# Chained spatial, neighbour and channel attention with Hartley-domain enhancement, four images

A Trainium2 kernel in raw Bass, and a series of changes to it. Each change is traced through the code, then its result is given.

The kernel takes four images of 128 channels by 1024 positions through chained attention blocks, then applies a frequency-domain correction to all four. Each compute engine walks the same schedule of named steps in three phases: the first block for image 0, a steady phase that runs the first block of image `a` beside the later blocks of image `b = a - 1`, and a last phase for image 3. TensorE writes most matmul results into two PSUM tiles used in turn, while `acc0` and `acc1` collect the attention sums. Each use of a tile in these phases is announced on `tile_full` and returned on `tile_free`, with counts computed from the step's position by `slot` and `used`. Named semaphores, many of them counted per image, order the other buffers among the DMA queue, TensorE, ScalarE, VectorE and GPSIMD.

## The inputs

The reference program's inputs, by name, type and shape:

~~~text
x: float32 [4, 128, 32, 32]
L0_conv_w_conv: float32 [64, 128]
L0_conv_w_gap: float32 [128, 128]
L1_conv_q_w: float32 [16, 128]
L1_conv_q_b: float32 [16]
L1_conv_q_g: float32 [16]
L1_conv_q_beta: float32 [16]
L1_conv_q_mean: float32 [16]
L1_conv_q_var: float32 [16]
L1_conv_k_w: float32 [16, 128]
L1_conv_k_b: float32 [16]
L1_conv_k_g: float32 [16]
L1_conv_k_beta: float32 [16]
L1_conv_k_mean: float32 [16]
L1_conv_k_var: float32 [16]
L1_conv_v_w: float32 [128, 128]
L1_conv_v_b: float32 [128]
L1_conv_v_g: float32 [128]
L1_conv_v_beta: float32 [128]
L1_conv_v_mean: float32 [128]
L1_conv_v_var: float32 [128]
L1_conv_gamma: float32 [1]
L2_conv_wa: float32 [16, 128]
L2_conv_ga: float32 [16]
L2_conv_ba: float32 [16]
L2_conv_ma: float32 [16]
L2_conv_va: float32 [16]
L2_conv_ws: float32 [16, 128]
L2_conv_gs: float32 [16]
L2_conv_bs: float32 [16]
L2_conv_ms: float32 [16]
L2_conv_vs: float32 [16]
L2_conv_gama: float32 [1]
L3_conv_w_in: float32 [16, 128]
L3_conv_w_out: float32 [128, 16]
~~~

## The kernel

This version passes the check below. Parts that the changes do not touch are left out, as marked.

~~~python
from contextlib import ExitStack
import numpy as np
import concourse.bass as bass
from concourse import mybir
ALU = mybir.AluOpType
ACT = mybir.ActivationFunctionType
AX = mybir.AxisListType
F32 = mybir.dt.float32
F32R = mybir.dt.float32r
BF16 = mybir.dt.bfloat16
P = 128
B, C, H, W = 4, 128, 32, 32
N = H * W
HALF = N // 2
CH = N // P
POOL = 8
HID = C // 8
G = 32
KS3 = 3 * G
WIN = P + 2 * W
WPAD = 256
M = 16
BM = B * M
NBINS = 90
EPS = 1e-5
Q, K, A_, S_, V = range(5)
RING = 3
L0_HEAD = [("split", 0), ("gap", 0), ("gate", 0), ("val0", 0)]
def l0_chunk(i):
    s = [("gram", i)]
    if i >= 1:
        s += [("norm0", i - 1), ("mix", i - 1)]
    return s
L0_CHUNKS = [l0_chunk(i) for i in range(CH)]
L0_TAIL = [("norm0", CH - 1), ("mix", CH - 1), ("x1", 0)]
L0_ALL = L0_HEAD + sum(L0_CHUNKS, []) + L0_TAIL
SCORES = [[("score", i)] for i in range(CH)]
ATTEND = [[("scoreT", j)] + ([("attend", j - 1)] if j else []) for j in range(CH)]
L1_HEAD = [("qproj", 0), ("kproj", 0), ("val1", 0)]
L2_HEAD = [("aproj", 0), ("sproj", 0), ("x2T", 0)]
L2_MID = [[("near", 0)], [("near", 1)], [("chan", 0)], [("shift2", 0)], [("chanT", 0)],
          [("nearT", 0)], [("nearT", 1)], [("join", 0)]]
L2_TAIL = [("x3", 0), ("xproj", 0)]
L12_ALL = (L1_HEAD + sum(SCORES, []) + [("shift1", 0)] + sum(ATTEND, [])
           + [("attend", CH - 1), ("x2", 0)] + L2_HEAD + sum(L2_MID, []) + L2_TAIL)
def steady():
    s = L1_HEAD + L0_HEAD
    for i in range(CH):
        s = s + SCORES[i] + (L0_CHUNKS[i // 2] if i % 2 == 0 else [])
    s = s + [("shift1", 0)] + L0_CHUNKS[4]
    for j in range(CH):
        s = s + ATTEND[j]
    s = s + [("attend", CH - 1), ("x2", 0)] + L0_CHUNKS[5] + L2_HEAD
    rest = [[("near", 0), ("near", 1)], [("chan", 0)], L0_CHUNKS[6], [("shift2", 0), ("chanT", 0)],
            L0_CHUNKS[7], [("nearT", 0), ("nearT", 1)], L0_TAIL[:2], [("join", 0)], L0_TAIL[2:], L2_TAIL]
    return s + sum(rest, [])
STEADY = steady()
USES_TILE = {"gap", "gate", "val0", "gram", "qproj", "kproj", "val1", "score", "shift1", "scoreT",
             "aproj", "sproj", "x2T", "near", "chan", "shift2", "chanT", "nearT", "xproj"}
def tiles_of(schedule):
    return {s: n for n, s in enumerate(x for x in schedule if x[0] in USES_TILE)}
T_FIRST, T_STEADY, T_LAST = tiles_of(L0_ALL), tiles_of(STEADY), tiles_of(L12_ALL)
class Phase:
    def __init__(self, schedule, tiles, a, b, base, turn, per_turn):
        self.schedule, self.tiles, self.a, self.b = schedule, tiles, a, b
        self.base, self.turn, self.per_turn = base, turn, per_turn
    def slot(self, step):
        return (self.base + self.tiles[step]) % 2
    def used(self, step):
        return self.turn * (self.per_turn // 2) + (self.base + self.tiles[step]) // 2
def phases(engine):
    n1, n2 = len(T_FIRST), len(T_STEADY)
    assert n2 % 2 == 0
    yield Phase(L0_ALL, T_FIRST, 0, None, 0, 0, 0)
    if UNROLL:
        for t in range(B - 1):
            yield Phase(STEADY, T_STEADY, t + 1, t, n1, t, n2)
    else:
        with engine.Fori(0, B - 1) as t:
            yield Phase(STEADY, T_STEADY, t + 1, t, n1, t, n2)
    yield Phase(L12_ALL, T_LAST, None, B - 1, n1 + n2 * (B - 1), 0, 0)
UNROLL = True
def conv_seq(nc, x, rows_w, rows_p, scal, wg_t, w_conv, win_t, wout_t, ident_in, near_in, chain_in,
             flip_in, cas_in, bins_in, region_in, gains_in, out):
    with ExitStack() as ctx:
        def sb(name, shape, dt=F32):
            return ctx.enter_context(nc.sbuf_tensor(name, shape, dt))
        def sem(name):
            return ctx.enter_context(nc.semaphore(name))
        tile = [ctx.enter_context(nc.psum_tensor(f"tile{i}", [P, N], F32)) for i in range(2)]
        acc0 = ctx.enter_context(nc.psum_tensor("acc0", [P, N], F32))
        acc1 = ctx.enter_context(nc.psum_tensor("acc1", [P, N], F32))
# ... lines 93 to 118 left out
        dev = sb("dev", [P, 5])
        dev2 = sb("dev2", [P, 5])
        dev3 = sb("dev3", [P, 5])
        bias = sb("bias", [P, 5])
        vb = sb("vb", [P, 1])
        keep = sb("keep", [P, 1])
        rws = sb("rws", [P, 5, P])
        wT = sb("wT", [P, 5, P])
        xin = sb("xin", [P, B, N])
        xh = sb("xh", [P, N], F32R)
        xl = sb("xl", [P, N], F32R)
        pooled = sb("pooled", [P, POOL * POOL])
        gapT = sb("gapT", [POOL * POOL, P])
# ... lines 132 to 185 left out
        gain = sb("gain", [P, CH, B])
        coef = sb("coef", [P, CH, BM])
        xe = zneg[0:BM, :]
        yout = x3
        tile_full = [sem(f"tile_full{i}") for i in range(2)]
        tile_free = [sem(f"tile_free{i}") for i in range(2)]
        names = """x_first_in x_rest_in weights_in const_in cas_in std_ready small_dve bias_ready wfold_ready wT_full wT_ready
            masks_ready diag_zero
            xh_ready xl_ready pooled_ready gapT_ready gate_h_ready gate_ready v0_ready
            nmax0_ready e0_ready rec0_ready v0n_ready e0_used acc0_full x1_ready
            full_ready hi_ready q_ready k_ready v1_ready nmax1_ready sum1_ready log1_ready shf_ready shf_h_ready diag_ready
            qs2_ready e1_ready e1_used acc1_full x2_ready a_ready s_ready
            x2T_ready nmaxc_ready ec_ready recc_ready ecn_ready ecT_ready e2_ready xkeep_ready
# ... lines 199 to 201 left out
            y_full y_ready out_written""".split()
        s = {n: sem(n) for n in names}
        block = ctx.enter_context(nc.Block())
        @block.sync
        def _(sp):
            for b in range(B):
                sp.dma_start(xin[:, b, :], x[b]).then_inc(s["x_rest_in" if b else "x_first_in"], 16)
                if b == 0:
                    for dst, src in ((ident, ident_in), (wgT, wg_t), (wc, w_conv), (rp, rows_p), (rw, rows_w),
                                     (sc, scal)):
                        sp.dma_start(dst[:], src).then_inc(s["weights_in"], 16)
            for dst, src in ((near, near_in), (chain, chain_in), (winT, win_t)):
                sp.dma_start(dst[:], src).then_inc(s["const_in"], 16)
            for dst, src in ((woutT, wout_t), (flip, flip_in), (bins, bins_in), (region, region_in),
                             (gains, gains_in)):
                sp.dma_start(dst[:], src).then_inc(s["cas_in"], 16)
            for j in range(CH):
                sp.dma_start(cas[:, j, :], cas_in[:, j, :]).then_inc(s["cas_in"], 16)
            for b in range(B):
                sp.wait_ge(s["y_ready"], b + 1)
                sp.dma_start(out[b], yout[:, b, :]).then_inc(s["out_written"], 16)
            sp.wait_ge(s["out_written"], 16 * B)
        @block.tensor
        def _(pe):
            def mm(o, lhsT, rhs, start, stop, skip=False):
                return nc.tensor.matmul(o, lhsT, rhs, start=start, stop=stop, skip_group_check=skip)
            pe.wait_ge(s["weights_in"], 16 * 6)
            pe.wait_ge(s["wfold_ready"], 5)
            for k in range(5):
                bank = acc1 if k < 4 else acc0
                last = nc.tensor.transpose(bank[:, (k % 4) * P:(k % 4 + 1) * P], rws[:, k, :], ident[:])
            last.then_inc(s["wT_full"], 1)
            pe.wait_ge(s["wT_ready"], 2)
            for ph in phases(pe):
                a, b = ph.a, ph.b
                def begin(step):
                    pe.wait_ge(tile_free[ph.slot(step)], ph.used(step))
                    return tile[ph.slot(step)]
                def end(step, ins):
                    ins.then_inc(tile_full[ph.slot(step)], 1)
                for step in ph.schedule:
                    name, i = step
# ... lines 244 to 248 left out
                    elif name == "gate":
                        pe.wait_ge(s["gapT_ready"], a + 1)
                        t = begin(step)
                        end(step, mm(t[:, 0:P], wc[:], gapT[:], True, True))
                    elif name == "val0":
                        pe.wait_ge(s["gate_ready"], a + 1)
                        pe.wait_ge(s["xl_ready"], a + 1)
                        t = begin(step)
# ... lines 257 to 382 left out
                    elif name == "xproj":
                        pe.wait_ge(s["x3s_ready"], b + 1)
                        pe.wait_ge(s["const_in"], 16 * 3)
                        t = begin(step)
                        x3v = x3s[:].rearrange("p (r j) -> p j r", j=CH)
                        for u in range(CH):
                            last = mm(t[:, u * M:(u + 1) * M], x3v[:, u], winT[:], True, True)
                        end(step, last)
            pe.wait_ge(s["cas_in"], 16 * (5 + CH))
            pe.wait_ge(s["xp_ready"], B)
            casv = cas[:].rearrange("p u (r j) -> p u j r", j=CH)
            for j in range(CH):
# ... lines 395 to 427 left out
        def _(act):
            act.wait_ge(s["small_dve"], 1)
            nc.scalar.activation(std[:], var[:], ACT.Sqrt).then_inc(s["std_ready"], 1)
            act.wait_ge(s["wT_full"], 1)
            nc.scalar.activation(wT[:, 0:4, :], acc1[:, 0:4 * P].rearrange("p (k c) -> p k c", k=4),
                                 ACT.Copy).then_inc(s["wT_ready"], 1)
            nc.scalar.activation(wT[:, 4, :], acc0[:, 0:P], ACT.Copy).then_inc(s["wT_ready"], 1)
            for ph in phases(act):
                a, b = ph.a, ph.b
                def take(step):
                    act.wait_ge(tile_full[ph.slot(step)], ph.used(step) + 1)
                    return tile[ph.slot(step)]
                def free(step, ins):
                    ins.then_inc(tile_free[ph.slot(step)], 1)
                for step in ph.schedule:
                    name, i = step
                    if name == "gap":
                        t = take(step)
                        nc.scalar.activation(gapT[:], t[0:POOL * POOL, 0:P], ACT.Relu,
                                             scale=float(POOL * POOL) / N).then_inc(s["gapT_ready"], 1)
                        act.wait_ge(s["gapT_ready"], a + 1)
                        act.sem_inc(tile_free[ph.slot(step)], 1)
                    elif name == "gate":
                        t = take(step)
                        nc.scalar.activation(gate_h[:], t[:, 0:P], ACT.Copy).then_inc(s["gate_h_ready"], 1)
                    elif name == "val0":
                        t = take(step)
                        if True:
                            act.wait_ge(s["v0n_ready"], a * CH)
                        nc.scalar.activation(v0[:].rearrange("p u c -> p (u c)"), t[:, :],
                                             ACT.Copy).then_inc(s["v0_ready"], 1)
                        act.wait_ge(s["v0_ready"], a + 1)
                        act.sem_inc(tile_free[ph.slot(step)], 1)
                    elif name == "gram":
                        t = take(step)
                        act.wait_ge(s["nmax0_ready"], a * CH + i + 1)
                        if not (isinstance(a, int) and a == 0 and i < RING):
                            act.wait_ge(s["e0_used"], a * CH + i - RING + 1)
                        nc.scalar.activation(e0[:, i % RING, :], t[:, :], ACT.Exp, bias=nmax0[:, i:i + 1],
                                             accum_out=sum0[:, i:i + 1]).then_inc(s["e0_ready"], 1)
                        act.wait_ge(s["e0_ready"], a * CH + i + 1)
                        act.sem_inc(tile_free[ph.slot(step)], 1)
                    elif name in ("qproj", "kproj"):
                        k = Q if name == "qproj" else K
                        t = take(step)
                        act.wait_ge(s["bias_ready"], 2)
                        if k == Q:
                            act.wait_ge(s["qs2_ready"], 2 * b)
                        nc.scalar.activation((qs if k == Q else ks)[:], t[0:KS3, :], ACT.Identity,
                                             bias=bias[0:KS3, k:k + 1]).then_inc(s["hi_ready"], 1)
                    elif name in ("aproj", "sproj"):
                        k = A_ if name == "aproj" else S_
                        t = take(step)
                        if k == A_:
                            act.wait_ge(s["e1_ready"], (b + 1) * CH)
                        nc.scalar.activation((qs if k == A_ else ks)[:], t[0:KS3, :], ACT.Relu,
                                             bias=bias[0:KS3, k:k + 1]).then_inc(s["hi_ready"], 1)
                    elif name == "val1":
                        t = take(step)
                        act.wait_ge(s["e1_used"], b * CH)
                        nc.scalar.activation(v1[:].rearrange("p u c -> p (u c)"), t[:, :],
                                             ACT.Copy).then_inc(s["v1_ready"], 1)
                        act.wait_ge(s["v1_ready"], b + 1)
                        act.sem_inc(tile_free[ph.slot(step)], 1)
                    elif name == "score":
                        t = take(step)
                        act.wait_ge(s["nmax1_ready"], b * (CH + 2) + i + 1)
                        nc.scalar.activation(junk[:], t[:, :], ACT.Exp, bias=nmax1[:, i:i + 1],
                                             accum_out=sum1[:, i:i + 1]).then_inc(s["sum1_ready"], 1)
                        act.wait_ge(s["sum1_ready"], b * 2 * CH + i + 1)
                        act.sem_inc(tile_free[ph.slot(step)], 1)
                    elif name in ("shift1", "shift2"):
                        r = 1 if name == "shift1" else 2
                        act.wait_ge(s["sum1_ready"], b * 2 * CH + CH * r)
                        nc.scalar.activation(log1[:], sum1[:], ACT.Ln).then_inc(s["log1_ready"], 1)
                    elif name == "scoreT":
                        t = take(step)
                        if not (isinstance(b, int) and b == 0 and i < RING):
                            act.wait_ge(s["e1_used"], b * CH + i - RING + 1)
                        nc.scalar.activation(e1[:, i % RING, :], t[:, :], ACT.Exp).then_inc(s["e1_ready"], 1)
                        act.wait_ge(s["e1_ready"], b * CH + i + 1)
                        act.sem_inc(tile_free[ph.slot(step)], 1)
                    elif name == "x2T":
                        t = take(step)
                        act.wait_ge(s["acc1_full"], b)
                        nc.scalar.activation(x2T[:].rearrange("p u c -> p (u c)"), t[:, :],
                                             ACT.Copy).then_inc(s["x2T_ready"], 1)
                        act.wait_ge(s["x2T_ready"], b + 1)
                        act.sem_inc(tile_free[ph.slot(step)], 1)
                    elif name == "chan":
                        t = take(step)
                        act.wait_ge(s["nmaxc_ready"], b + 1)
                        nc.scalar.activation(ec[:], t[:, 0:P], ACT.Exp, bias=nmaxc[:], accum_out=sumc[:]
                                             ).then_inc(s["ec_ready"], 1)
                        act.wait_ge(s["ec_ready"], b + 1)
                        act.sem_inc(tile_free[ph.slot(step)], 1)
                    elif name == "chanT":
                        t = take(step)
                        nc.scalar.activation(ecT[:], t[:, 0:P], ACT.Copy).then_inc(s["ecT_ready"], 1)
                        act.wait_ge(s["ecT_ready"], b + 1)
                        act.sem_inc(tile_free[ph.slot(step)], 1)
                    elif name == "near":
                        t = take(step)
                        act.wait_ge(s["nmax1_ready"], b * (CH + 2) + CH + i + 1)
                        if i == 0:
                            act.wait_ge(s["shf_ready"], 2 * b + 1)
                        for u in range(4 * i, 4 * i + 4):
                            nc.scalar.activation(junk[:, (u % 4) * WPAD:(u % 4) * WPAD + WIN], t[:, (u % 4) * WPAD:(u % 4) * WPAD + WIN], ACT.Exp,
                                                 bias=nmax1[:, u:u + 1], accum_out=sum1[:, u:u + 1]
                                                 ).then_inc(s["sum1_ready"], 1)
                        act.wait_ge(s["sum1_ready"], b * 2 * CH + CH + 4 * i + 4)
                        act.sem_inc(tile_free[ph.slot(step)], 1)
                    elif name == "nearT":
                        t = take(step)
                        tv = t[:, :].rearrange("p (u w) -> p u w", w=WPAD)[:, :, 0:WIN]
                        nc.scalar.activation(e2[:, 4 * i:4 * i + 4, :], tv, ACT.Exp).then_inc(s["e2_ready"], 1)
                        act.wait_ge(s["e2_ready"], 2 * b + i + 1)
                        act.sem_inc(tile_free[ph.slot(step)], 1)
                    elif name == "x3":
                        act.wait_ge(s["zneg_ready"], b + 1)
                        nc.scalar.activation(zexp[:], zneg[:], ACT.Exp).then_inc(s["zexp_ready"], 1)
            act.wait_ge(s["hart_full"], 1)
            nc.scalar.activation(power[:].rearrange("p j m -> p (j m)"), acc0[:, 0:HALF],
                                 ACT.Square).then_inc(s["power_ready"], 1)
            nc.scalar.activation(hart[:].rearrange("p j m -> p (j m)"), acc0[:, 0:HALF],
                                 ACT.Copy).then_inc(s["hart_ready"], 1)
            act.wait_ge(s["both_ready"], 1)
            nc.scalar.activation(mag[:], both[:], ACT.Sqrt, scale=0.5).then_inc(s["mag_ready"], 1)
            act.wait_ge(s["selT_full"], 1)
            nc.scalar.activation(selT[:], acc1[0:NBINS, HALF:HALF + B], ACT.Copy).then_inc(s["selT_ready"], 1)
# ... lines 558 to 560 left out
        def _(dve):
            vec = nc.vector
            par = [rp[:, :, i] for i in range(6)]
            dve.wait_ge(s["weights_in"], 16 * 6)
            vec.tensor_scalar(var[:], par[4], EPS, None, ALU.add).then_inc(s["small_dve"], 1)
            dve.wait_ge(s["std_ready"], 1)
            small = [1]
            def link(ins):
                small[0] += 1
                ins.then_inc(s["small_dve"], 1)
                dve.wait_ge(s["small_dve"], small[0])
            link(vec.reciprocal(rstd[:], std[:]))
            link(vec.tensor_tensor(nwt[:], rstd[:], rstd[:], ALU.mult))
# ... lines 574 to 578 left out
            link(vec.tensor_tensor(dev2[:], dev[:], scale[:], ALU.mult))
            link(vec.tensor_tensor(dev3[:], dev2[:], par[2], ALU.add))
            vec.tensor_tensor(bias[:], dev3[:], par[5], ALU.add).then_inc(s["bias_ready"], 1)
            link(vec.tensor_tensor(scale[:, V:V + 1], scale[:, V:V + 1], sc[:, 0:1], ALU.mult))
            link(vec.tensor_tensor(vb[:], dev3[:, V:V + 1], sc[:, 0:1], ALU.mult))
            link(vec.tensor_scalar(keep[:], sc[:, 1:2], -1.0, 1.0, ALU.mult, ALU.add))
            for k in range(5):
                vec.tensor_scalar(rws[:, k, :], rw[:, k, :], scale[:, k:k + 1], None,
                                  ALU.mult).then_inc(s["wfold_ready"], 1)
            dve.wait_ge(s["bias_ready"], 1)
            dve.sem_inc(s["bias_ready"], 1)
            for ph in phases(dve):
                a, b = ph.a, ph.b
                def take(step):
                    dve.wait_ge(tile_full[ph.slot(step)], ph.used(step) + 1)
                    return tile[ph.slot(step)]
                for step in ph.schedule:
                    name, i = step
                    if name == "split":
                        if isinstance(a, int) and a == 0:
                            dve.wait_ge(s["x_first_in"], 16)
                        else:
                            dve.wait_ge(s["x_rest_in"], 16 * (B - 1))
                            dve.wait_ge(s["e0_used"], a * CH)
                        xa = xin[:, a, :]
                        vec.tensor_copy(xh[:], xa).then_inc(s["xh_ready"], 1)
                        xv = xa.rearrange("p (y r x c) -> p y x r c", y=POOL, r=H // POOL, x=POOL)
                        vec.tensor_reduce(pooled[:].rearrange("p (y x) -> p y x", y=POOL), xv, AX.XY,
                                          ALU.add).then_inc(s["pooled_ready"], 1)
                        dve.wait_ge(s["xh_ready"], a + 1)
                        vec.tensor_tensor(xl[:], xa, xh[:].bitcast(F32), ALU.subtract).then_inc(s["xl_ready"], 1)
                    elif name == "gate":
                        t = take(step)
                        dve.wait_ge(s["gate_h_ready"], a + 1)
                        vec.tensor_tensor(gate_l[:], t[:, 0:P], gate_h[:].bitcast(F32),
                                          ALU.subtract).then_inc(s["gate_ready"], 1)
                        dve.wait_ge(s["gate_ready"], a + 1)
                        dve.sem_inc(tile_free[ph.slot(step)], 1)
                    elif name == "gram":
                        t = take(step)
                        vec.tensor_reduce(nmax0[:, i:i + 1], t[:, :], AX.X, ALU.max,
                                          negate=True).then_inc(s["nmax0_ready"], 1)
                    elif name == "norm0":
                        dve.wait_ge(s["e0_ready"], a * CH + i + 1)
                        dve.wait_ge(s["v0_ready"], a + 1)
                        vec.reciprocal(rec0[:, i:i + 1], sum0[:, i:i + 1]).then_inc(s["rec0_ready"], 1)
                        dve.wait_ge(s["rec0_ready"], a * CH + i + 1)
                        vec.tensor_scalar(v0n[:, i, :], v0[:, i, :], rec0[:, i:i + 1], None,
                                          ALU.mult).then_inc(s["v0n_ready"], 1)
                    elif name == "x1":
                        dve.wait_ge(s["e0_used"], (a + 1) * CH)
                        vec.tensor_tensor(x1[:], acc0[:, :], xin[:, a, :], ALU.add).then_inc(s["x1_ready"], 1)
                    elif name in ("qproj", "kproj"):
                        k = Q if name == "qproj" else K
                        r = slice(2 * G, 3 * G) if k == Q else slice(G, 2 * G)
                        dst = (qs if k == Q else ks)[r, :]
                        t = take(step)
                        dve.wait_ge(s["hi_ready"], 4 * b + 1 + (k == K))
                        vec.scalar_tensor_tensor(out=dst, in0=t[r, :], scalar=bias[r, k:k + 1],
                                                 in1=dst.bitcast(F32), op0=ALU.add, op1=ALU.subtract
                                                 ).then_inc(s["q_ready" if k == Q else "k_ready"], 1)
                        dve.wait_ge(s["q_ready" if k == Q else "k_ready"], b + 1)
                        dve.sem_inc(tile_free[ph.slot(step)], 1)
                    elif name in ("aproj", "sproj"):
                        k = A_ if name == "aproj" else S_
                        r = slice(2 * G, 3 * G) if k == A_ else slice(G, 2 * G)
                        dst = (qs if k == A_ else ks)[r, :]
                        t = take(step)
                        dve.wait_ge(s["hi_ready"], 4 * b + 3 + (k == S_))
                        vec.tensor_scalar(full[r, k - A_, :], t[r, :], bias[r, k:k + 1], 0.0, ALU.add,
                                          ALU.max).then_inc(s["full_ready"], 1)
                        dve.wait_ge(s["full_ready"], 2 * b + 1 + (k == S_))
                        dve.sem_inc(tile_free[ph.slot(step)], 1)
                        vec.tensor_tensor(dst, full[r, k - A_, :], dst.bitcast(F32), ALU.subtract
                                          ).then_inc(s["a_ready" if k == A_ else "s_ready"], 1)
                    elif name == "score":
                        t = take(step)
                        vec.tensor_reduce(nmax1[:, i:i + 1], t[:, :], AX.X, ALU.max,
                                          negate=True).then_inc(s["nmax1_ready"], 1)
                    elif name in ("shift1", "shift2"):
                        n = 2 * b + (1 if name == "shift1" else 2)
                        dve.wait_ge(s["log1_ready"], n)
                        vec.tensor_tensor(shf[:], nmax1[:], log1[:], ALU.subtract).then_inc(s["shf_ready"], 1)
                        dve.wait_ge(s["shf_ready"], n)
                        vec.tensor_copy(shf_h[:], shf[:]).then_inc(s["shf_h_ready"], 1)
# ... lines 664 to 672 left out
                        vec.tensor_tensor(qs2[:], t[0:KS3, :], qs[:].bitcast(F32), ALU.add
                                          ).then_inc(s["qs2_ready"], 1)
                        dve.wait_ge(s["qs2_ready"], n)
                        dve.sem_inc(tile_free[ph.slot(step)], 1)
                    elif name == "x2":
                        dve.wait_ge(s["e1_used"], (b + 1) * CH)
                        vec.scalar_tensor_tensor(out=x2[:], in0=acc1[:, :], scalar=vb[:], in1=x1[:],
                                                 op0=ALU.add, op1=ALU.add).then_inc(s["x2_ready"], 1)
                    elif name == "near":
                        t = take(step)
                        tv = t[:, :].rearrange("p (u w) -> p u w", w=WPAD)[:, :, 0:WIN]
                        vec.tensor_reduce(nmax1[:, 4 * i:4 * i + 4], tv, AX.X, ALU.max,
                                          negate=True).then_inc(s["nmax1_ready"], 1)
                    elif name == "chan":
                        t = take(step)
                        vec.tensor_reduce(nmaxc[:], t[:, 0:P], AX.X, ALU.max, negate=True
                                          ).then_inc(s["nmaxc_ready"], 1)
                        dve.wait_ge(s["ec_ready"], b + 1)
                        vec.reciprocal(recc[:], sumc[:]).then_inc(s["recc_ready"], 1)
                        dve.wait_ge(s["recc_ready"], b + 1)
# ... lines 693 to 720 left out
            def step(ins):
                count[0] += 1
                ins.then_inc(s["pick"], 1)
                dve.wait_ge(s["pick"], count[0])
            NB = NBINS
# ... lines 726 to 747 left out
            dve.wait_ge(s["masks_ready"], 4)
            def first_of_max(vals, top, hit, key, low, pick):
                step(vec.tensor_reduce(top, vals, AX.X, ALU.max))
                step(vec.tensor_scalar(hit, vals, top, None, ALU.is_equal))
                step(vec.tensor_tensor(key, hit, ramp[:], ALU.mult))
                step(vec.tensor_reduce(low, key, AX.X, ALU.min))
                step(vec.tensor_scalar(pick, ramp[:], low, None, ALU.is_equal))
# ... lines 755 to 759 left out
            vec.scalar_tensor_tensor(out=sel[5][:], in0=sel[3][:], scalar=one[:, 5:6], in1=sel[2][:],
                                     op0=ALU.mult, op1=ALU.add).then_inc(s["sel_ready"], 1)
            dve.wait_ge(s["enh_full"], 1)
            vec.tensor_scalar(enh[:].rearrange("p s j b -> p (s j b)"), acc1[:, HALF + 64:HALF + 64 + 2 * CH * B],
                              1.0, None, ALU.min).then_inc(s["enh_chain"], 1)
            dve.wait_ge(s["enh_chain"], 1)
            vec.tensor_tensor(enh2[:], enh[:, 0], enh[:, 1], ALU.add).then_inc(s["enh_chain"], 1)
# ... lines 767 to 778 left out
            for b in range(B):
                t = (acc1, tile[0], tile[1], acc0)[b]
                dve.wait_ge(s["y_full"], b + 1)
                dve.wait_ge(s["x3_ready"], B)
                vec.tensor_tensor(yout[:, b, :], t[:, :], x3[:, b, :], ALU.add).then_inc(s["y_ready"], 1)
        @block.gpsimd
        def _(pool):
            gp = nc.gpsimd
            gp.memset(diag[:], 0.0).then_inc(s["diag_zero"], 1)
            pool.wait_ge(s["weights_in"], 16 * 6)
            pool.wait_ge(s["const_in"], 16 * 3)
            gp.tensor_copy(identb[:], ident[:]).then_inc(s["masks_ready"], 1)
            gp.tensor_copy(nearb[:], near[:]).then_inc(s["masks_ready"], 1)
            gp.tensor_copy(chainb[:], chain[:]).then_inc(s["masks_ready"], 1)
            gp.iota(ramp[:], pattern=[[1, NBINS]], base=-NBINS, channel_multiplier=0,
                    allow_small_or_imprecise_dtypes=True).then_inc(s["masks_ready"], 1)
            for ph in phases(pool):
                b = ph.b
                for step in ph.schedule:
                    name, i = step
                    if name == "x2":
                        pool.wait_ge(s["x2_ready"], b + 1)
                        pool.wait_ge(s["x3s_ready"], b)
                        gp.tensor_scalar(xkeep[:], x2[:], keep[:], sc[:, 1:2], ALU.mult,
                                         ALU.subtract).then_inc(s["xkeep_ready"], 1)
                    elif name == "x3":
                        pool.wait_ge(s["x3s_ready"], b + 1)
                        gp.tensor_copy(x3[:, b, :], x3s[:]).then_inc(s["x3_ready"], 1)
def _tables():
    f = np.float32
    idx = np.arange(N)
    kh, kw = idx // W, idx % W
    turn = (np.outer(kh, kh) + np.outer(kw, kw)) % H
    ang = 2 * np.pi * np.arange(H) / H
    cas = ((np.cos(ang) + np.sin(ang)) / H)[turn].astype(f)
    order = idx.reshape(P, CH).T
    cas = np.ascontiguousarray(cas[order].transpose(1, 0, 2))
    neg = ((-kh) % H) * W + (-kw) % W
    where = np.empty(N, int)
    where[order.ravel()] = np.arange(N) % P
    flip = np.zeros((P, 2, P), f)
    for kind, j in ((0, 0), (1, 1)):
        for p in range(P):
            flip[where[neg[order[j, p]]], kind, p] = 1
    pi = f(np.pi)
    y, xx = ((kh + H // 2) % H).astype(f), ((kw + W // 2) % W).astype(f)
    r = np.sqrt((y - H // 2) ** 2 + (xx - W // 2) ** 2)
    theta = (np.arctan2((y - f(H // 2)).astype(float), xx - f(W // 2)).astype(f) + pi).astype(f)
    high = (r > f(0.3 * (H // 2))).astype(f)
    edges = _edges()
    mod = np.mod(theta, pi).astype(f)
    bin_of = np.clip(np.searchsorted(edges, mod, side="left") - 1, 0, NBINS - 1)
    onehot = np.zeros((N, NBINS), f)
    onehot[idx, bin_of] = high
    bins = np.ascontiguousarray(onehot[order].transpose(1, 0, 2))
    centre = ((edges[:-1] + edges[1:]) * f(0.5)).astype(f)
    diff = np.abs(theta[None] - centre[:, None])
    diff = np.minimum(diff, pi - diff)
    inside = ((diff <= f(np.radians(15.0))) & (high[None] > 0)).astype(f)
    region = np.stack([inside[:, order], inside[:, neg[order]]], 1)
    assert (high == high[neg]).all()
    gains = np.stack([np.where(high > 0, f(0.8), f(1.0)), f(0.2) * high], -1).astype(f)[order].transpose(1, 0, 2)
    n, m = np.arange(P), np.arange(WIN)
    di = np.abs((n // W + 1)[:, None] - (m // W)[None])
    dj = np.abs((n % W)[:, None] - (m % W)[None])
    adj = (di <= 1) & (dj <= 1) & ~((di == 0) & (dj == 0))
    near = np.full((P, 3, WIN), -9e15, f)
    for kind, ok in enumerate((m >= 0, m >= W, m < WIN - W)):
        near[:, kind][adj & ok[None]] = 0
    c = np.arange(C)
    chain = np.where(np.abs(c[:, None] - c[None]) == 1, f(0), f(-9e15)).astype(f)
    return dict(ident_in=np.eye(P, dtype=f), near_in=near, chain_in=chain, flip_in=flip, cas_in=cas, bins_in=bins,
                region_in=np.ascontiguousarray(region), gains_in=np.ascontiguousarray(gains))
def _edges():
    f = np.float32
    inner = np.arange(NBINS, dtype=f) * (f(1) / f(NBINS) * f(np.pi))
    return np.concatenate([inner, np.array([np.pi], f)])
# ... lines 856 to 875 left out
def kernel(**inputs):
# ... lines 877 to 892 left out
    for name, v in data.items():
        v = _np.ascontiguousarray(v)
        arrays["in_" + name] = v
        args[name] = nc.dram_tensor("in_" + name, v.shape, _mybir.dt.from_np(v.dtype), kind="ExternalInput").ap()
    args["out"] = nc.dram_tensor("out_0", (B, C, N), _mybir.dt.float32, kind="ExternalOutput").ap()
# ... lines 898 to 901 left out
~~~

## The check

Each version is built for the chip and then run in the instruction-level simulator with its race detector on. The run must end, and the outputs must be finite and agree with the reference within bounds. A version can fail by a data race (a PSUM bank conflict among them), a semaphore race, a deadlock, NaN or inf, wrong values, a read of memory that it has not written, or a refusal by the build. The simulator fills memory that was never written with NaN and refuses most reads of bytes that still belong to an earlier tile.

## Change 1, to the kernel above

~~~diff
--- before.py
+++ after.py
@@ -432,21 +432,18 @@
             nc.scalar.activation(wT[:, 0:4, :], acc1[:, 0:4 * P].rearrange("p (k c) -> p k c", k=4),
                                  ACT.Copy).then_inc(s["wT_ready"], 1)
             nc.scalar.activation(wT[:, 4, :], acc0[:, 0:P], ACT.Copy).then_inc(s["wT_ready"], 1)
+            act.preload_act_table_set("natural_log_exp_and_others")
             for ph in phases(act):
                 a, b = ph.a, ph.b
                 def take(step):
                     act.wait_ge(tile_full[ph.slot(step)], ph.used(step) + 1)
                     return tile[ph.slot(step)]
-                def free(step, ins):
-                    ins.then_inc(tile_free[ph.slot(step)], 1)
                 for step in ph.schedule:
                     name, i = step
                     if name == "gap":
                         t = take(step)
                         nc.scalar.activation(gapT[:], t[0:POOL * POOL, 0:P], ACT.Relu,
                                              scale=float(POOL * POOL) / N).then_inc(s["gapT_ready"], 1)
-                        act.wait_ge(s["gapT_ready"], a + 1)
-                        act.sem_inc(tile_free[ph.slot(step)], 1)
                     elif name == "gate":
                         t = take(step)
                         nc.scalar.activation(gate_h[:], t[:, 0:P], ACT.Copy).then_inc(s["gate_h_ready"], 1)
~~~

The change adds a `preload_act_table_set` call for `natural_log_exp_and_others` before ScalarE's phase loop, drops the helper `free`, and drops the wait and `tile_free` increment after the `gap` activation. Two things are to be checked: whether `tile_free` for `gap`'s slot reaches every count that TensorE's `begin` waits for, and whether each later ScalarE function runs with a table set that holds it.

`tiles_of(L0_ALL)` numbers `gap` 0, `gate` 1, `val0` 2 and `gram` 0 as 3. With `base` 0, `gap` and `val0` share slot 0, and `used` for `val0` is 1, so `begin` waits for `tile_free[0]` at 1. The removed `act.sem_inc(tile_free[ph.slot(step)], 1)` supplied that 1; VectorE's `gate` increment goes to slot 1. No line of ScalarE's phase loop calls `free`.

The next increment of `tile_free[0]` stands in ScalarE's `val0` branch. Its `take` first needs `tile_full[0]` at 2: `gap` accounts for 1, and the second is `val0`'s own matmul, held behind `begin`. VectorE stops in `take` for `gram` 0, which needs `tile_full[1]` at 2 and comes after `val0` on TensorE. TensorE waits for ScalarE and ScalarE for TensorE.

The loop's functions are Relu, Copy, Exp, Identity and Ln. The Trainium skill (ScalarE: Activation LUTs) puts exp and ln in this set and the cheap functions in every set; another set is loaded before the later `Sqrt`. That place holds, but TensorE never passes `val0` of image 0.

Verdict: it deadlocks.

Result: the version deadlocked.

~~~text
DeadlockException: Deadlock detected!
simulate(): machine quiescent with 42 timeline(s) still parked — deadlock:
  core 0 I-106: parked on DeviceAcquire { device: Engine { engine: PE, component: WAIT_STAGE }, role: OTHER, parts: DeviceParts { mask: 65535, mode: 0 } }
  core 0 I-106: parked on SemWait { wait: SyncWait { sync_type: semaphore, id: 102, ant_name: Some("tile_free0"), wait_mode: sem_ge_imm, wait_value: Some(1), wait_reg: None }, receive_overhead_ns: 29 }
  core 0 I-107: parked on DeviceAcquire { device: Engine { engine: PE, component: WAIT_STAGE }, role: OTHER, parts: DeviceParts { mask: 65535, mode: 0 } }
  core 0 I-108: parked on DeviceAcquire { device: Engine { engine: PE, component: WAIT_STAGE }, role: OTHER, parts: DeviceParts { mask: 65535, mode: 0 } }
[cut]
~~~

## Change 2, to the kernel above

~~~diff
--- before.py
+++ after.py
@@ -189,7 +189,7 @@
         yout = x3
         tile_full = [sem(f"tile_full{i}") for i in range(2)]
         tile_free = [sem(f"tile_free{i}") for i in range(2)]
-        names = """x_first_in x_rest_in weights_in const_in cas_in std_ready small_dve bias_ready wfold_ready wT_full wT_ready
+        names = """x_in weights_in const_in cas_in std_ready small_dve bias_ready wfold_ready wT_full wT_ready
             masks_ready diag_zero
             xh_ready xl_ready pooled_ready gapT_ready gate_h_ready gate_ready v0_ready
             nmax0_ready e0_ready rec0_ready v0n_ready e0_used acc0_full x1_ready
@@ -205,7 +205,7 @@
         @block.sync
         def _(sp):
             for b in range(B):
-                sp.dma_start(xin[:, b, :], x[b]).then_inc(s["x_rest_in" if b else "x_first_in"], 16)
+                sp.dma_start(xin[:, b, :], x[b]).then_inc(s["x_in"], 16)
                 if b == 0:
                     for dst, src in ((ident, ident_in), (wgT, wg_t), (wc, w_conv), (rp, rows_p), (rw, rows_w),
                                      (sc, scal)):
@@ -532,7 +532,7 @@
                         if i == 0:
                             act.wait_ge(s["shf_ready"], 2 * b + 1)
                         for u in range(4 * i, 4 * i + 4):
-                            nc.scalar.activation(junk[:, (u % 4) * WPAD:(u % 4) * WPAD + WIN], t[:, (u % 4) * WPAD:(u % 4) * WPAD + WIN], ACT.Exp,
+                            nc.scalar.activation(junk[:, 0:WIN], t[:, (u % 4) * WPAD:(u % 4) * WPAD + WIN], ACT.Exp,
                                                  bias=nmax1[:, u:u + 1], accum_out=sum1[:, u:u + 1]
                                                  ).then_inc(s["sum1_ready"], 1)
                         act.wait_ge(s["sum1_ready"], b * 2 * CH + CH + 4 * i + 4)
@@ -595,10 +595,8 @@
                 for step in ph.schedule:
                     name, i = step
                     if name == "split":
-                        if isinstance(a, int) and a == 0:
-                            dve.wait_ge(s["x_first_in"], 16)
-                        else:
-                            dve.wait_ge(s["x_rest_in"], 16 * (B - 1))
+                        dve.wait_ge(s["x_in"], (a + 1) * 16)
+                        if not (isinstance(a, int) and a == 0):
                             dve.wait_ge(s["e0_used"], a * CH)
                         xa = xin[:, a, :]
                         vec.tensor_copy(xh[:], xa).then_inc(s["xh_ready"], 1)
~~~

The change makes all four image loads increment one semaphore, `x_in`, on which `split` waits for `(a + 1) * 16`, and sends all the `near` activations' outputs to `junk[:, 0:WIN]`. Two things are to be checked: whether `x_in` at `(a + 1) * 16` means that all of `xin[:, a, :]` has landed, and whether successive `near` writes to the same columns of `junk` are ordered.

The sync queue issues the four loads of `xin[:, b, :]` with no wait between them, each adding 16 to `x_in`. In the first turn of `STEADY`, `a` is 1, so VectorE's `split` waits for 32. No line holds back the loads of images 2 and 3 until image 1 has landed.

The Trainium skill (DMA: Bandwidth & Descriptors) says that a load's 16 is made of separate increments by engines that finish independently, and that loads in flight on one semaphore can fill each other's count. Sixteen from image 0, fifteen from image 1 and one from image 2 make 32 while part of image 1 is missing. The wait can thus be met by a load other than the one it names, and `vec.tensor_copy(xh[:], xa)` may read bytes not yet written. The `e0_used` wait that follows says nothing of loads.

The four activations of a `near` step now write `junk[:, 0:WIN]` with no wait between them. No printed line reads `junk`; only the separate `sum1` columns are kept, so no value depends on that order. In `STEADY`, `near` also stands after `split`, so the ambiguous wait is met first.

Verdict: it fails with a semaphore race.

Result: the version failed with a semaphore race.

~~~text
SemaphoreRace: DVE (I-2663) waits for semaphore $104 x_in >= 32, which can be met by SP (I-59) (incremented it to 32) and also by SP (I-61) (incremented it to 64): on hardware the wait may pass after either.
~~~

## Change 3, to the kernel above

This one passes the check and is taken as given; later changes start from it.

~~~diff
--- before.py
+++ after.py
@@ -39,7 +39,7 @@
 L1_HEAD = [("qproj", 0), ("kproj", 0), ("val1", 0)]
 L2_HEAD = [("aproj", 0), ("sproj", 0), ("x2T", 0)]
 L2_MID = [[("near", 0)], [("near", 1)], [("chan", 0)], [("shift2", 0)], [("chanT", 0)],
-          [("nearT", 0)], [("nearT", 1)], [("join", 0)]]
+          [("nearT", 0)], [("nearT", 1)], [("xkeep", 0), ("join", 0)]]
 L2_TAIL = [("x3", 0), ("xproj", 0)]
 L12_ALL = (L1_HEAD + sum(SCORES, []) + [("shift1", 0)] + sum(ATTEND, [])
            + [("attend", CH - 1), ("x2", 0)] + L2_HEAD + sum(L2_MID, []) + L2_TAIL)
@@ -52,7 +52,7 @@
         s = s + ATTEND[j]
     s = s + [("attend", CH - 1), ("x2", 0)] + L0_CHUNKS[5] + L2_HEAD
     rest = [[("near", 0), ("near", 1)], [("chan", 0)], L0_CHUNKS[6], [("shift2", 0), ("chanT", 0)],
-            L0_CHUNKS[7], [("nearT", 0), ("nearT", 1)], L0_TAIL[:2], [("join", 0)], L0_TAIL[2:], L2_TAIL]
+            L0_CHUNKS[7], [("nearT", 0), ("nearT", 1)], L0_TAIL[:2], [("xkeep", 0), ("join", 0)], L0_TAIL[2:], L2_TAIL]
     return s + sum(rest, [])
 STEADY = steady()
 USES_TILE = {"gap", "gate", "val0", "gram", "qproj", "kproj", "val1", "score", "shift1", "scoreT",
@@ -79,7 +79,7 @@
         with engine.Fori(0, B - 1) as t:
             yield Phase(STEADY, T_STEADY, t + 1, t, n1, t, n2)
     yield Phase(L12_ALL, T_LAST, None, B - 1, n1 + n2 * (B - 1), 0, 0)
-UNROLL = True
+UNROLL = False
 def conv_seq(nc, x, rows_w, rows_p, scal, wg_t, w_conv, win_t, wout_t, ident_in, near_in, chain_in,
              flip_in, cas_in, bins_in, region_in, gains_in, out):
     with ExitStack() as ctx:
@@ -122,6 +122,7 @@
         bias = sb("bias", [P, 5])
         vb = sb("vb", [P, 1])
         keep = sb("keep", [P, 1])
+        ngama = sb("ngama", [P, 1])
         rws = sb("rws", [P, 5, P])
         wT = sb("wT", [P, 5, P])
         xin = sb("xin", [P, B, N])
@@ -461,8 +462,7 @@
                     elif name == "gram":
                         t = take(step)
                         act.wait_ge(s["nmax0_ready"], a * CH + i + 1)
-                        if not (isinstance(a, int) and a == 0 and i < RING):
-                            act.wait_ge(s["e0_used"], a * CH + i - RING + 1)
+                        act.wait_ge(s["e0_used"], a * CH + max(i - RING + 1, 0))
                         nc.scalar.activation(e0[:, i % RING, :], t[:, :], ACT.Exp, bias=nmax0[:, i:i + 1],
                                              accum_out=sum0[:, i:i + 1]).then_inc(s["e0_ready"], 1)
                         act.wait_ge(s["e0_ready"], a * CH + i + 1)
@@ -502,8 +502,7 @@
                         nc.scalar.activation(log1[:], sum1[:], ACT.Ln).then_inc(s["log1_ready"], 1)
                     elif name == "scoreT":
                         t = take(step)
-                        if not (isinstance(b, int) and b == 0 and i < RING):
-                            act.wait_ge(s["e1_used"], b * CH + i - RING + 1)
+                        act.wait_ge(s["e1_used"], b * CH + max(i - RING + 1, 0))
                         nc.scalar.activation(e1[:, i % RING, :], t[:, :], ACT.Exp).then_inc(s["e1_ready"], 1)
                         act.wait_ge(s["e1_ready"], b * CH + i + 1)
                         act.sem_inc(tile_free[ph.slot(step)], 1)
@@ -514,6 +513,11 @@
                                              ACT.Copy).then_inc(s["x2T_ready"], 1)
                         act.wait_ge(s["x2T_ready"], b + 1)
                         act.sem_inc(tile_free[ph.slot(step)], 1)
+                    elif name == "xkeep":
+                        act.wait_ge(s["x2_ready"], b + 1)
+                        act.wait_ge(s["x3s_ready"], b)
+                        nc.scalar.activation(xkeep[:], x2[:], ACT.Identity, scale=keep[:], bias=ngama[:]
+                                             ).then_inc(s["xkeep_ready"], 1)
                     elif name == "chan":
                         t = take(step)
                         act.wait_ge(s["nmaxc_ready"], b + 1)
@@ -582,6 +586,7 @@
             link(vec.tensor_tensor(scale[:, V:V + 1], scale[:, V:V + 1], sc[:, 0:1], ALU.mult))
             link(vec.tensor_tensor(vb[:], dev3[:, V:V + 1], sc[:, 0:1], ALU.mult))
             link(vec.tensor_scalar(keep[:], sc[:, 1:2], -1.0, 1.0, ALU.mult, ALU.add))
+            link(vec.tensor_scalar(ngama[:], sc[:, 1:2], -1.0, None, ALU.mult))
             for k in range(5):
                 vec.tensor_scalar(rws[:, k, :], rw[:, k, :], scale[:, k:k + 1], None,
                                   ALU.mult).then_inc(s["wfold_ready"], 1)
@@ -796,12 +801,7 @@
                 b = ph.b
                 for step in ph.schedule:
                     name, i = step
-                    if name == "x2":
-                        pool.wait_ge(s["x2_ready"], b + 1)
-                        pool.wait_ge(s["x3s_ready"], b)
-                        gp.tensor_scalar(xkeep[:], x2[:], keep[:], sc[:, 1:2], ALU.mult,
-                                         ALU.subtract).then_inc(s["xkeep_ready"], 1)
-                    elif name == "x3":
+                    if name == "x3":
                         pool.wait_ge(s["x3s_ready"], b + 1)
                         gp.tensor_copy(x3[:, b, :], x3s[:]).then_inc(s["x3_ready"], 1)
 def _tables():
~~~

## Change 4, on top of change 3

~~~diff
--- before.py
+++ after.py
@@ -545,8 +545,6 @@
                         t = take(step)
                         tv = t[:, :].rearrange("p (u w) -> p u w", w=WPAD)[:, :, 0:WIN]
                         nc.scalar.activation(e2[:, 4 * i:4 * i + 4, :], tv, ACT.Exp).then_inc(s["e2_ready"], 1)
-                        act.wait_ge(s["e2_ready"], 2 * b + i + 1)
-                        act.sem_inc(tile_free[ph.slot(step)], 1)
                     elif name == "x3":
                         act.wait_ge(s["zneg_ready"], b + 1)
                         nc.scalar.activation(zexp[:], zneg[:], ACT.Exp).then_inc(s["zexp_ready"], 1)
@@ -617,8 +615,6 @@
                         dve.wait_ge(s["gate_h_ready"], a + 1)
                         vec.tensor_tensor(gate_l[:], t[:, 0:P], gate_h[:].bitcast(F32),
                                           ALU.subtract).then_inc(s["gate_ready"], 1)
-                        dve.wait_ge(s["gate_ready"], a + 1)
-                        dve.sem_inc(tile_free[ph.slot(step)], 1)
                     elif name == "gram":
                         t = take(step)
                         vec.tensor_reduce(nmax0[:, i:i + 1], t[:, :], AX.X, ALU.max,
@@ -642,8 +638,6 @@
                         vec.scalar_tensor_tensor(out=dst, in0=t[r, :], scalar=bias[r, k:k + 1],
                                                  in1=dst.bitcast(F32), op0=ALU.add, op1=ALU.subtract
                                                  ).then_inc(s["q_ready" if k == Q else "k_ready"], 1)
-                        dve.wait_ge(s["q_ready" if k == Q else "k_ready"], b + 1)
-                        dve.sem_inc(tile_free[ph.slot(step)], 1)
                     elif name in ("aproj", "sproj"):
                         k = A_ if name == "aproj" else S_
                         r = slice(2 * G, 3 * G) if k == A_ else slice(G, 2 * G)
~~~

The change deletes the completion waits and `tile_free` increments that followed ScalarE's `nearT` activation and VectorE's `gate`, `qproj` and `kproj` instructions. Two things are to be checked: whether `tile_free` for each slot still reaches the `ph.used(step)` count that `begin` waits for, and whether each tile is rewritten only after the reads that produce `e2`, `gate_l`, `qs` and `ks` have finished.

In the first phase, ahead of the loop, the tiles are `gap` 0, `gate` 1, `val0` 2 and `gram` 0 as 3. `gate` and `gram` 0 share slot 1, and `used` for `gram` 0 is 1, so its `begin` needs `tile_free[1]` at 1. ScalarE's `gate` branch has no increment, and the diff deletes VectorE's, so the count stays 0 after `gate`.

The next increment of `tile_free[1]` follows ScalarE's Exp for `gram` 0. That branch begins with `take`, which waits for `tile_full[1]` at 2; `gate` gave 1, and the second is the matmul of `gram` 0 itself. VectorE's `gram` branch waits in `take` for the same 2. TensorE waits for ScalarE, ScalarE waits for TensorE, and neither enters the loop.

The reads of `gate`'s tile are still safe: VectorE's subtraction follows `gate_h_ready`, and TensorE's `val0` waits for `gate_ready` before `gram` 0. `qproj`, `kproj` and `nearT` lose a `tile_free` increment each as well, but they belong to later phases, so `gate`'s missing count stops the kernel first.

Verdict: it deadlocks.

Result: the version deadlocked.

~~~text
DeadlockException: Deadlock detected!
simulate(): machine quiescent with 19 timeline(s) still parked — deadlock:
  Core 0: PE waits for ACT, ACT waits for PE.
  The program has branches, so an instruction said to be still to come may never run.
  Core 0: PE is stuck at I-132 (Matmult, kernel.py:228): tile_free1 (Sem103) is 0 and must be >= 1. ACT I-1103 (EventSemaphore, just before kernel.py:466) would add 1, but comes 3 instructions after I-1100, where ACT is stuck; 35 more instructions would add to it.
  Core 0: ACT is stuck at I-1100 (EventSemaphore, just before kernel.py:4
~~~
